# A change to a kernel

A Trainium2 kernel in raw Bass. Each change is traced through the code before it is run; then its result is given, and at the end why.

## The inputs

From the reference program:

~~~python
kernel_name = 'mk_adaln_ffn_d1_seqx_r4_7bb747'
~~~

The reference program's inputs, by name, type and shape:

~~~text
x: float32 [32, 64, 1024]
itok_B_8_3872: int32 [32]
L0_cond_log_dt: float32 [64]
L0_cond_C: float32 [64, 64, 2]
L0_cond_log_A_real: float32 [64, 64]
L0_cond_A_imag: float32 [64, 64]
L0_cond_D: float32 [64]
L0_ffn_gate_w: float32 [16, 1024]
L0_ffn_u: float32 [1792, 1024]
L0_ffn_g: float32 [1792, 1024]
L0_ffn_d: float32 [1024, 1792]
~~~

## The kernel

This version passes the check below. Parts that the changes do not touch are left out, as marked.

~~~python
import math
from contextlib import ExitStack
import concourse.bass as bass
from concourse import mybir
B, H, L = 32, 64, 1024
N = 64
P = 128
E, INTER, K = 16, 112, 2
TOK = B * H
C = L // P
HG = P // B
G = H // HG
LO = 32
SEG = 3 * LO
KROW = L + P
MT = -(-K * TOK // P) + E - 1
# ... lines 17 to 24 left out
ROUND = 1.5 * 2.0**23
# ... lines 26 to 29 left out
Q = 32
MC = MT + 1
R = 4
RY = 8
WB = 6
# ... lines 35 to 42 stand in the diff
    fp32, i32, u32 = mybir.dt.float32, mybir.dt.int32, mybir.dt.uint32
    ALU, ACT, AX = mybir.AluOpType, mybir.ActivationFunctionType, mybir.AxisListType
    ctx = ExitStack()
    with ctx:
        def sb(name, shape, dt=fp32):
            return ctx.enter_context(nc.sbuf_tensor(name, shape, dt))
        def pb(name, shape, dt=fp32):
            return ctx.enter_context(nc.psum_tensor(name, shape, dt))
        def sem(name):
            return ctx.enter_context(nc.semaphore(name))
        k_rows = nc.dram_tensor("k_rows", [H, KROW], fp32)
        y_rows = nc.dram_tensor("y_rows", [TOK, L], fp32).ap()
        early = 3 * WE + WE - 512
        flat = sb("arena", [P, early + H * 2 * LO + 2 * HG * C * B + 2 * C * P + 2 * HG * L])
        at = early
        mag = flat[:, at:at + H * 2 * LO].rearrange("p (h l) -> p h l", h=H)
        at += H * 2 * LO
        u_t = flat[:, at:at + 2 * HG * C * B].rearrange("p (s h n) -> p s h n", s=2, h=HG)
        at += 2 * HG * C * B
        y_t = flat[:, at:at + 2 * C * P].rearrange("p (s h c b) -> p s h c b", s=2, h=HG, c=C)
        at += 2 * C * P
# ... lines 64 to 70 stand in the diff
        tmp = sb("tmp", [P, 24, H])
        tmp_i = sb("tmp_i", [P, 2, H], i32)
        decay = sb("decay", [P, H])
# ... lines 74 to 93 left out
        ident = sb("ident", [P, P])
        gate_w = sb("gate_w", [P, C, Q])
        fold = sb("fold", [P, E])
# ... lines 97 to 100 left out
        iota_row = sb("iota_row", [P, P])
        not_before = sb("not_before", [P, P])
        ones = sb("ones", [P, P])
        token_no = sb("token_no", [P, K * G])
# ... lines 105 to 107 left out
        weight = sb("weight", [P, K, G])
        norm = sb("norm", [P, G])
        expert = sb("expert", [P, K, G])
        chosen = sb("chosen", [P, K, G, E])
        both = sb("both", [P, E, G])
        not_first_a = sb("not_first_a", [P, E, GA])
        not_first_b = sb("not_first_b", [P, E, GB])
        run_a = sb("run_a", [P, E, GA])
        run_b = sb("run_b", [P, E, GB])
        marked = sb("marked", [P, K, G, E])
# ... lines 118 to 123 stand in the diff
        dest_a = sb("dest_a", [P, E, GA])
        dest_b = sb("dest_b", [P, E, GB])
        slot_q = sb("slot_q", [P, K * G])
        named = sb("named", [P, MC])
        shift = sb("shift", [P, MC])
        slot_weight = sb("slot_weight", [P, MC])
        from_row = sb("from_row", [P, MC], i32)
        passed = sb("passed", [P, MC, E])
# ... lines 132 to 135 left out
        landed_at = sb("landed_at", [P, MC])
        enters = sb("enters", [P, MC])
# ... lines 138 to 144 stand in the diff
        hid_t = sb("hid_t", [INTER, 2, P])
        conv_ps = pb("conv_ps", [P, HG, 512])
        k_bank = pb("k_bank", [P, 512])
        k_ps = k_bank[0:LO, 0:HG * LO].rearrange("p (h n) -> p h n", h=HG)
        later_a = k_bank[:, 0:E * GA].rearrange("p (e g) -> p e g", e=E)
# ... lines 150 to 156 stand in the diff
        turn_ps = pb("turn_ps", [P, 3, 512])
        gate_ps = turn_ps[:, 0:2, 0:P]
# ... lines 159 to 163 left out
        ys_cleared = sem("ys_cleared")
# ... lines 165 to 178 left out
        mag_made = sem("mag_made")
# ... lines 180 to 185 left out
        factors_made = sem("factors_made")
        k_made = sem("k_made")
# ... lines 188 to 195 stand in the diff
        log_made = sem("log_made")
        blocks_made = sem("blocks_made")
# ... lines 198 to 200 left out
        fold_made = sem("fold_made")
# ... lines 202 to 205 left out
        spread_made = sem("spread_made")
        spread_exp = sem("spread_exp")
# ... lines 208 to 217 stand in the diff
        enters_made = sem("enters_made")
        weights_ready = sem("weights_ready")
# ... lines 220 to 230 left out
        w_in = [sem(f"w_in{i}") for i in range(WB)]
        gathered = [sem(f"gathered{i}") for i in range(RY)]
        scattered = [sem(f"scattered{i}") for i in range(R)]
# ... lines 234 to 245 left out
        def _(sp):
            sp.dma_start(par[:, :, :], params).then_inc(par_in, 16)
            sp.dma_start(skip_row[:, :], skip).then_inc(par_in, 16)
            sp.dma_start(len_i[:, :], lengths.partition_broadcast(P)).then_inc(len_in, 16)
            sp.dma_start(gate_w[:, :, :], gate_t).then_inc(gate_in, 16)
            for g in range(2):
                sp.dma_start(u_t[:, g, :, :], x_time[:, g * HG:(g + 1) * HG, :]).then_inc(u_in[g], 16)
            def copy_x(q):
                part = slice(q * (TOK // 8), (q + 1) * (TOK // 8))
                sp.dma_start(out[part, :], x_rows[part, :]).then_inc(x_copied, 16)
            sp.wait_ge(ys_cleared, 1)
            sp.dma_start(out[TOK:, :], ys[:, 0, :]).then_inc(spare_out, 16)
            sp.wait_ge(zero_made, 1)
            sp.dma_start(k_rows.ap()[:, 0:P - 1], zero[:, 0:P - 1]).then_inc(pads_out, 16)
            for q in range(6):
                copy_x(q)
            sp.wait_ge(pads_out, 16)
            def load_expert(e):
                s = e % WB
                sp.dma_start(flat[:, s * WE:s * WE + C * GU], gu_t[e]).then_inc(w_in[s], 16)
                sp.dma_start(flat[0:INTER, s * WE + C * GU:(s + 1) * WE], d_t[e]).then_inc(w_in[s], 16)
            for g in range(G):
                p, i = g % 2, g // 2
# ... lines 269 to 296 stand in the diff
            for e in range(WB, E):
                end = sp.value_load(ends_i[0:1, e - WB:e - WB + 1], min_val=1, max_val=MT)
                sp.wait_ge(down_done, end)
                load_expert(e)
                sp.wait_ge(w_in[e % WB], 32 * (e // WB + 1))
                sp.sem_inc(weights_ready, 1)
        @block.gpsimd
        def _(pool):
            made = [0]
            def link(ins):
                made[0] += 1
                ins.then_inc(pool_chain, 1)
                pool.wait_ge(pool_chain, made[0])
# ... lines 310 to 321 left out
            nc.gpsimd.memset(ys[:, 0, :], 0.0).then_inc(ys_cleared, 1)
# ... lines 323 to 337 left out
            def factors(g, p, first):
# ... lines 339 to 342 left out
                nc.gpsimd.tensor_tensor(am[:, p, :, :], wave[:, p, :, 0:LO],
                                        cs_re[:, hs(g)].unsqueeze(2).to_broadcast(bc), ALU.mult).then_inc(am_steps, 1)
                nc.gpsimd.tensor_tensor(am2[:, p, :, :], wave[:, p, :, LO:2 * LO],
                                        cs_im[:, hs(g)].unsqueeze(2).to_broadcast(bc), ALU.mult).then_inc(am_steps, 1)
# ... lines 347 to 351 left out
                nc.gpsimd.tensor_tensor(am[:, p, :, :], am[:, p, :, :], mag[:, hs(g), 0:LO],
                                        ALU.mult).then_inc(factors_made, 1)
            pool.wait_ge(pace_made, 1)
            phases(0, 0, True)
            phases(1, 1, True)
# ... lines 357 to 381 stand in the diff
                nc.gpsimd.indirect_dma_start(
                    out=ys_of[t % RY], out_offset=None, in_=y_rows,
                    in_offset=bass.IndirectOffsetOnAxis(ap=from_row[:, t:t + 1], axis=0),
                    bounds_check=TOK - 1, oob_is_err=False).then_inc(gathered[t % RY], 16)
            def scatter(t):
# ... lines 387 to 391 left out
                for s, count in zip(earlier, counts):
                    pool.wait_ge(scattered[s % R], count)
                nc.gpsimd.indirect_dma_start(
                    out=out, out_offset=bass.IndirectOffsetOnAxis(ap=from_row[:, t:t + 1], axis=0),
                    in_=od[:, t % R, :], in_offset=None, compute_op=ALU.add,
                    bounds_check=TOK - 1, oob_is_err=False).then_inc(scattered[t % R], 16)
# ... lines 398 to 404 stand in the diff
            for s in range(R):
                nc.gpsimd.indirect_dma_start(
                    out=out, out_offset=bass.IndirectOffsetOnAxis(ap=from_row[:, MT:MT + 1], axis=0),
                    in_=od[:, s, :], in_offset=None, compute_op=ALU.add,
                    bounds_check=TOK - 1, oob_is_err=False).then_inc(scattered[s], 16)
            pool.wait_ge(enters_made, R - 1)
            def tiles_of(lo, hi):
# ... lines 412 to 420 left out
                if hi > USUAL:
                    for p in range(R):
                        pool.wait_ge(scattered[p], 16 * ((hi - 1 - p) // R + 2))
            spans(pool, tiles_of)
            for p in range(R):
                pool.wait_ge(scattered[p], 16 * ((USUAL - 1 - p) // R + 2))
        @block.scalar
        def _(act):
            def growth(lo, hi):
                for h in range(lo, hi):
                    last = nc.scalar.activation(mag[:, h, :], steps[:, LO:], ACT.Exp, scale=decay[:, h:h + 1])
                last.then_inc(mag_made, 1)
# ... lines 433 to 438 left out
            def waves(g, p, first):
                act.wait_ge(angle_made, g + 1)
                if not first:
                    act.wait_ge(factors_made, g - 1)
                nc.scalar.activation(wave[:, p, :, :], angle[:, p, :, :], ACT.Sin, scale=TURN).then_inc(wave_made, 1)
            def rows_out(g, p):
                act.wait_ge(blocks_made, g + 1)
                for q in range(P // Q):
                    act.dma_start(bass.AP(y_rows.tensor, g * P * L + q * C * Q, [[L, B], [B * L, HG], [1, C * Q]]),
                                  y_blk[q * Q:(q + 1) * Q, p, :, :]).then_inc(y_stored[p], 16)
            def partials(g, p, first):
                act.wait_ge(gates_done, g + 1)
                if not first:
# ... lines 452 to 459 stand in the diff
                rows_out(p, p)
                partials(p, p, True)
                waves(5 + p, 1 - p, False)
            with act.Fori(1, (G - 6) // 2) as i:
                for p in range(2):
# ... lines 465 to 481 stand in the diff
                    act.wait_ge(gu_done, t - 1)
                nc.scalar.copy(ys_t[:, t % 2, 0:C // 2, :], ytr_ps[:, 0:L // 2].rearrange("p (c n) -> p c n", n=P)
# ... lines 484 to 489 left out
            def weigh_half(t):
                act.wait_ge(down_done, t + 1)
                act.wait_ge(scattered[t % R], 16 * (t // R + 1))
                nc.scalar.mul(od[:, t % R, 0:L // 2], down_ps[:, 0, :], slot_weight[:, t:t + 1]).then_inc(od_act, 1)
# ... lines 494 to 502 left out
            act.wait_ge(lists_made, 1)
            spans(act, tiles_of)
        @block.vector
        def _(dve):
            vec = nc.vector
            made = [0]
            def link(ins):
                made[0] += 1
                ins.then_inc(chain, 1)
                dve.wait_ge(chain, made[0])
            def links(*instructions):
                for ins in instructions:
                    ins.then_inc(chain, 1)
                made[0] += len(instructions)
                dve.wait_ge(chain, made[0])
            def tt(out, a, b, op):
                link(nc.vector.tensor_tensor(out, a, b, op))
            def ts(out, a, s1, s2, op0, op1):
                link(nc.vector.tensor_scalar(out, a, s1, s2, op0, op1))
            def stt(out, a, s, b, op0, op1):
                link(nc.vector.scalar_tensor_tensor(out, a, s, b, op0, op1))
# ... lines 524 to 595 left out
            def kernel_rows(g, p, i, first):
                dve.wait_ge(k_made, g + 1)
                if not first:
                    dve.wait_ge(k_stored[p], 16 * i)
                nc.vector.tensor_copy(k_sb[:, p, :, :], k_ps[:, :, :]).then_inc(k_copied, 1)
# ... lines 601 to 607 stand in the diff
                for h in range(HG):
                    dve.wait_ge(conv_done, g * HG + h + 1)
# ... lines 610 to 615 stand in the diff
                    dve.wait_ge(y_stored[p], 64 * i)
                nc.vector.transpose(y_blk[:, p, :, :].rearrange("p h n -> p (h n)"),
                                    y_t[:, p, :, :, :].rearrange("p h c b -> p (h c b)")).then_inc(blocks_made, 1)
# ... lines 619 to 630 stand in the diff
                links(*[nc.vector.tensor_tensor(chosen[:, k, lo:hi, :],
                                                expert[:, k, lo:hi].unsqueeze(2).to_broadcast([P, n, E]),
                                                iota_row[:, 0:E].unsqueeze(1).to_broadcast([P, n, E]),
# ... lines 634 to 648 stand in the diff
                                            not_first_a[:, :, :].rearrange("p e g -> p (e g)"),
# ... lines 650 to 669 stand in the diff
            for c in range(C):
                last = nc.vector.tensor_scalar(mask_t[:, c, :], len_f[:, :], time_col[:, c:c + 1], None,
                                               ALU.is_gt, ALU.bypass)
            last.then_inc(mask_ready, 1)
# ... lines 674 to 688 left out
            with dve.Fori(1, (G - 4) // 2) as i:
                for p in range(2):
                    kernel_rows(2 * i + 2 + p, p, i + 1, False)
                    outputs(2 * i + p, p, False)
# ... lines 693 to 717 stand in the diff
                                        count_b, 0.0, ALU.mult, ALU.add))
# ... lines 719 to 740 stand in the diff
            link(vec.reduce_sum(total[:, :], spread[:, :, :], AX.X))
            link(vec.reciprocal(total[:, :], total[:, :]))
# ... lines 743 to 756 stand in the diff
            ts(tile_f[:, 1, :], tile_e[:, :], 1.0, None, ALU.add, ALU.bypass)
            ts(tile_f[:, 0, :], tile_e[:, :], 1.0 / WB, -(WB - 1) / (2.0 * WB), ALU.mult, ALU.add)
# ... lines 759 to 772 stand in the diff
                    dve.wait_ge(gu_done, t - 1)
                nc.vector.tensor_copy(ys_t[:, t % 2, C // 2:, :], ytr_ps[:, L // 2:].rearrange("p (c n) -> p c n", n=P)
# ... lines 775 to 786 left out
            def weigh_rest(t):
                dve.wait_ge(down_done, t + 1)
                dve.wait_ge(scattered[t % R], 16 * (t // R + 1))
# ... lines 790 to 803 left out
        def _(pe):
            def products(g, p, first):
                pe.wait_ge(factors_made, g + 1)
                if not first:
                    pe.wait_ge(k_copied, g)
                for h in range(HG):
                    last = nc.tensor.matmul(k_ps[:, h, :], am[:, p, h, :], bm[:, p, h, :], start=True, stop=True)
                last.then_inc(k_made, 1)
            def convolve_channel(g, h, p, first):
                if not first:
                    pe.wait_ge(conv_read, g * HG + h - HG + 1)
                for d in range(C):
                    last = nc.tensor.matmul(conv_ps[:, h, d * B:C * B], toep[:, p, h, d * P:(d + 1) * P],
                                            u_t[:, p, h, 0:(C - d) * B], start=(d == 0), stop=(d == C - 1))
                last.then_inc(conv_done, 1)
            def gates(g, p, first):
# ... lines 820 to 822 left out
                for c in range(C):
                    q = c % (P // Q)
                    last = nc.tensor.matmul(gate_ps[q * Q:(q + 1) * Q, p, :], gate_w[:, c, :], y_t[:, p, :, c, :],
                                            start=(c < P // Q), stop=(c >= C - P // Q))
                last.then_inc(gates_done, 1)
            def route(g, p, first):
# ... lines 829 to 831 left out
                nc.tensor.matmul(logit_ps, parts[:, p, :], fold[:, :], start=True, stop=True
                                 ).then_inc(logits_done, 1)
# ... lines 834 to 840 stand in the diff
                    if g == 1 and h == 0:
                        pe.wait_ge(fold_made, 1)
                        gates(0, 0, True)
                    if g == 1 and h == 2:
                        route(0, 0, True)
# ... lines 846 to 860 stand in the diff
                        route(g - 1, 1 - p, False)
            def stay_awake(n, bank):
                for _ in range(n):
                    nc.tensor.matmul(bank, ones[:, :], ones[:, :], start=True, stop=True)
            pe.wait_ge(gate_in, 16)
            pe.wait_ge(consts_made, 1)
# ... lines 867 to 876 stand in the diff
            products(5, 1, False)
            convolve(3, 1, 1)
            products(6, 0, False)
            with pe.Fori(2, (G - 4) // 2) as i:
                for p in range(2):
# ... lines 882 to 909 stand in the diff
                for c in range(C):
# ... lines 911 to 918 stand in the diff
                for c in range(C):
                    last = nc.tensor.transpose(ytr_ps[:, c * P:(c + 1) * P], ys_of[t % RY][:, c * P:(c + 1) * P],
                                               ident[:, :])
                last.then_inc(turned, 1)
            def down(t):
# ... lines 924 to 927 left out
                for n in range(2):
                    last = nc.tensor.matmul(down_ps[:, n, :], hid_t[:, t % 2, :],
                                            flat[0:INTER, bass.ds(bufs[t] * WE + C * GU + n * (L // 2), L // 2)],
                                            start=True, stop=True)
                last.then_inc(down_done, 1)
            def turn_hidden(t):
                pe.wait_ge(hid_made, t + 1)
                nc.tensor.transpose(hid_ps, hid[:, t % 2, :], ident[:, :]).then_inc(hid_turned, 1)
            def tiles_of(lo, hi):
                turn(lo)
                if lo == 0:
# ... lines 939 to 947 stand in the diff
                down(hi - 1)
            spans(pe, tiles_of)
def kernel(x, itok_B_8_3872, L0_cond_log_dt, L0_cond_C, L0_cond_log_A_real, L0_cond_A_imag, L0_cond_D,
# ... lines 951 to 972 left out
    ins = [nc.dram_tensor(name, a.shape, mybir.dt.from_np(a.dtype), kind="ExternalInput").ap()
# ... lines 974 to 978 left out
~~~

## The check

Each version is built for the chip and then run in the instruction-level simulator with its race detector on. The run must end, and the outputs must be finite and agree with the reference within bounds. A version can fail by a data race, a semaphore race, a deadlock, NaN or inf, wrong values, a read of memory that it has not written, or a refusal by the build. The simulator fills memory that was never written with NaN and refuses most reads of bytes that still belong to an earlier tile. The race detector takes semaphore waits and drains, with what follows from them, as order. Queue order serves between TensorE's matmuls and transposes, except in the row-tile case below; on another engine it does not order a compute instruction's write after an earlier compute instruction's read, whatever the distance. It also counts as data races, when nothing orders them, two engines on one PSUM bank and 32-partition quadrant, reads included; two matmuls from different row tiles of one tiling mode into one bank and quadrant; and two Pool instructions in which different Q7 cores both read or both write the same 16 partitions, the cores being counted from each operand's start partition. A wait on an engine's compute instruction covers its earlier compute instructions. Most reads of SBUF or PSUM bytes last written under another tensor's name are refused, padding included.

## Change 1, to the kernel above

~~~diff
--- before.py
+++ after.py
@@ -35,8 +35,11 @@
 WE = C * GU + L
 USUAL = LEAST + E // 2
 SPANS = ((0, USUAL), (USUAL, USUAL + 4), (USUAL + 4, MT))
-GA = G - 3
+GA = G - 4
 GB = G - GA
+HALF = GA // 2
+COLS = tuple((k * G + g, 0) for k in range(K) for g in range(GA)) + tuple(
+    (k * G + g, 1) for k in range(K) for g in range(GA, G))
 NONE = 4 * K * TOK
 HALF_DOWN = (P - 1) / (2.0 * P)
 def build(nc, x_time, x_rows, lengths, params, skip, gate_t, gu_t, d_t, out):
@@ -64,7 +67,12 @@
         toep = flat[:, at:at + 2 * HG * L].rearrange("p (s h l) -> p s h l", s=2, h=HG)
         od = flat[:, at:at + R * L].rearrange("p (s n) -> p s n", s=R)
         ys_more = flat[:, at + R * L:at + 2 * R * L].rearrange("p (s n) -> p s n", s=R)
-        slot_tile = flat[:, at:at + 2 * K * G * MC].rearrange("p (j n) -> p j n", j=K * G)
+        slot_hot = flat[:, at:at + K * G * MC].rearrange("p (j n) -> p j n", j=K * G)
+        at += K * G * MC
+        hot_weight = flat[:, at:at + K * G * MC].rearrange("p (j n) -> p j n", j=K * G)
+        at += K * G * MC
+        hot_token = flat[:, at:at + K * GB * MC].rearrange("p (j n) -> p j n", j=K * GB)
+        row_token = flat[:, early:early + K * G * P].rearrange("p (j r) -> p j r", j=K * G)
         par = sb("par", [P, 5, H])
         LOGDT, LOGA, AIM, CRE, CIM = range(5)
         skip_row = sb("skip_row", [1, H])
@@ -118,6 +126,8 @@
         tile_off = sb("tile_off", [P, K * G])
         rank = sb("rank", [P, K, G])
         rank_q = sb("rank_q", [P, K, G])
+        halves = sb("halves", [P, 2, P])
+        fold_tiles = sb("fold_tiles", [P, MC])
         tiles = sb("tiles", [P, E])
         ends = sb("ends", [P, E])
         starts = sb("starts", [P, E])
@@ -138,7 +148,7 @@
         waits_i = sb("waits_i", [P, R - 1, MC], i32)
         ys = sb("ys", [P, RY - R, L])
         slot_row = ys[:, :, :].rearrange("p s n -> p (s n)").rearrange("p (j r) -> p j r", j=K * G)
-        ys_of = [ys[:, s, :] for s in range(RY - R)] + [ys_more[:, s, :] for s in range(R)]
+        ys_of = [ys_more[:, s, :] for s in range(R)] + [ys[:, s, :] for s in range(RY - R)]
         ys_t = sb("ys_t", [P, 2, C, P])
         silu = sb("silu", [P, 2, INTER])
         hid = sb("hid", [P, 2, INTER])
@@ -150,7 +160,9 @@
         count_a = k_bank[:, E * GA:2 * E * GA]
         later_b = conv_ps[:, 0, 0:E * GB].rearrange("p (e g) -> p e g", e=E)
         count_b = conv_ps[:, 1, 0:E * GB]
-        table_ps = conv_ps[:, 2, 0:2 * MC]
+        halves_ps = (conv_ps[:, 2, 0:P], conv_ps[:, 3, 0:P])
+        token_ps = conv_ps[:, 0, 0:MC]
+        weight_ps = conv_ps[:, 1, 0:MC]
         down_ps = conv_ps[:, 0:2, :]
         gu_ps = conv_ps[:, 2, 0:GU]
         hid_ps = conv_ps[0:INTER, 3, 0:P]
@@ -188,8 +200,7 @@
         k_copied = sem("k_copied")
         k_added = sem("k_added")
         k_stored = [sem(f"k_stored{i}") for i in range(2)]
-        toep_in = [sem(f"toep_in{i}") for i in range(2)]
-        toep_first = [[sem(f"toep_first{p}_{h}") for h in range(HG)] for p in range(2)]
+        toep_in = [[sem(f"toep_in{p}_{h}") for h in range(HG)] for p in range(2)]
         u_in = [sem(f"u_in{i}") for i in range(2)]
         conv_done = sem("conv_done")
         conv_read = sem("conv_read")
@@ -208,10 +219,17 @@
         chosen_made = sem("chosen_made")
         counted = sem("counted")
         hot_made = sem("hot_made")
+        weighted = sem("weighted")
+        late_tokens = sem("late_tokens")
         rows_made = sem("rows_made")
+        row_tokens = sem("row_tokens")
         ranks_begun = sem("ranks_begun")
+        tables_begun = sem("tables_begun")
+        halves_summed = [sem(f"halves_summed{i}") for i in range(2)]
+        halves_copied = [sem(f"halves_copied{i}") for i in range(2)]
         sources_made = sem("sources_made")
-        table_made = sem("table_made")
+        tokens_out = sem("tokens_out")
+        weights_out = sem("weights_out")
         lists_made = sem("lists_made")
         experts_made = sem("experts_made")
         ends_made = sem("ends_made")
@@ -269,28 +287,25 @@
                 sp.wait_ge(k_added, g + 1)
                 sp.dma_start(bass.AP(k_rows, g * HG * KROW + P - 1, [[LO, LO], [KROW, HG], [1, LO]]),
                              k_sb[:, p, :, :]).then_inc(k_stored[p], 16)
-                if g >= 2:
-                    sp.wait_ge(conv_done, (g - 1) * HG)
-                    sp.dma_start(u_t[:, p, :, :], x_time[:, g * HG:(g + 1) * HG, :]).then_inc(u_in[p], 16)
                 sp.wait_ge(k_stored[p], 16 * (i + 1))
-                if g < 2:
-                    for h in range(HG):
-                        sp.dma_start(toep[:, p, h, :], bass.AP(k_rows, (g * HG + h) * KROW, [[1, P], [1, L]])
-                                     ).then_inc(toep_first[p][h], 16)
-                else:
-                    sp.dma_start(toep[:, p, :, :], bass.AP(k_rows, g * HG * KROW, [[1, P], [KROW, HG], [1, L]])
-                                 ).then_inc(toep_in[p], 16)
+                for h in range(HG):
+                    if g >= 2:
+                        sp.wait_ge(conv_done, (g - 2) * HG + h + 1)
+                        sp.dma_start(u_t[:, p, h, :], x_time[:, g * HG + h, :]).then_inc(toep_in[p][h], 16)
+                    sp.dma_start(toep[:, p, h, :], bass.AP(k_rows, (g * HG + h) * KROW, [[1, P], [1, L]])
+                                 ).then_inc(toep_in[p][h], 16)
             for e in range(3):
                 load_expert(e)
             for q in range(6, 8):
                 copy_x(q)
-            sp.wait_ge(factors_made, G)
-            load_expert(3)
-            load_expert(4)
-            sp.wait_ge(conv_done, G * HG)
-            load_expert(5)
-            for e in range(WB):
-                sp.wait_ge(w_in[e % WB], 32)
+            for e in range(3):
+                sp.wait_ge(w_in[e], 32)
+                sp.sem_inc(weights_ready, 1)
+            sp.wait_ge(tokens_out, 1)
+            for e in range(3, WB):
+                load_expert(e)
+            for e in range(3, WB):
+                sp.wait_ge(w_in[e], 32)
                 sp.sem_inc(weights_ready, 1)
             sp.wait_ge(ends_made, 1)
             sp.wait_ge(lists_made, 1)
@@ -357,25 +372,34 @@
             link(nc.gpsimd.tensor_tensor(tmp[:, 22, :], tmp[:, 5, :], tmp[:, 5, :], ALU.mult))
             link(nc.gpsimd.tensor_tensor(tmp[:, 23, :], par[:, AIM, :], par[:, AIM, :], ALU.mult))
             nc.gpsimd.tensor_tensor(tmp[:, 22, :], tmp[:, 22, :], tmp[:, 23, :], ALU.add).then_inc(square_made, 1)
+            link(nc.gpsimd.tensor_tensor(fold[:, :], ident[:, 0:E], ident[:, Q:Q + E], ALU.add))
+            link(nc.gpsimd.tensor_tensor(fold[:, :], fold[:, :], ident[:, 2 * Q:2 * Q + E], ALU.add))
+            nc.gpsimd.tensor_tensor(fold[:, :], fold[:, :], ident[:, 3 * Q:3 * Q + E], ALU.add).then_inc(fold_made, 1)
+            nc.gpsimd.tensor_tensor(fold_tiles[:, :], ident[:, 0:MC], ident[:, P // 2:P // 2 + MC], ALU.add)
+            nc.gpsimd.memset(halves[:, :, :], 0.0)
+            nc.gpsimd.memset(not_first_a[:, :, :], 1.0)
+            link(nc.gpsimd.memset(not_first_b[:, :, :], 1.0))
+            nc.gpsimd.memset(not_first_a[:, :, 0:1], 0.0).then_inc(starts_marked, 1)
+            nc.gpsimd.memset(not_first_b[:, :, 0:1], 0.0).then_inc(starts_marked, 1)
+            nc.gpsimd.memset(ys[:, 1:, :], 0.0).then_inc(ys_cleared, 1)
             pool.wait_ge(coef_made, 2)
             pool.wait_ge(mag_made, 1)
             for p in range(2):
                 factors(p, p, True)
                 phases(2 + p, p, False)
-            link(nc.gpsimd.tensor_tensor(fold[:, :], ident[:, 0:E], ident[:, Q:Q + E], ALU.add))
-            link(nc.gpsimd.tensor_tensor(fold[:, :], fold[:, :], ident[:, 2 * Q:2 * Q + E], ALU.add))
-            nc.gpsimd.tensor_tensor(fold[:, :], fold[:, :], ident[:, 3 * Q:3 * Q + E], ALU.add).then_inc(fold_made, 1)
-            nc.gpsimd.memset(not_first_a[:, :, :], 1.0)
-            link(nc.gpsimd.memset(not_first_b[:, :, :], 1.0))
-            nc.gpsimd.memset(not_first_a[:, :, 0:1], 0.0).then_inc(starts_marked, 1)
-            nc.gpsimd.memset(not_first_b[:, :, 0:1], 0.0).then_inc(starts_marked, 1)
-            pool.wait_ge(mag_made, 2)
+            pool.wait_ge(mag_made, 3)
             with pool.Fori(1, G // 2 - 1) as i:
                 for p in range(2):
                     factors(2 * i + p, p, False)
                     phases(2 * i + 2 + p, p, False)
             for p in range(2):
                 factors(G - 2 + p, p, False)
+            pool.wait_ge(hot_made, 2 * K)
+            for k in range(K):
+                js = slice(k * G + GA, (k + 1) * G)
+                nc.gpsimd.tensor_tensor(hot_token[:, k * GB:(k + 1) * GB, :], slot_hot[:, js, :],
+                                        token_no[:, js].unsqueeze(2).to_broadcast([P, GB, MC]),
+                                        ALU.mult).then_inc(late_tokens, 1)
             def gather(t):
                 if t >= RY:
                     pool.wait_ge(turned, t - RY + 1)
@@ -398,7 +422,10 @@
             pool.wait_ge(sources_made, 1)
             for p in range(2):
                 pool.wait_ge(y_stored[p], 64 * (G // 2))
-            for t in range(RY):
+            for t in range(R):
+                gather(t)
+            pool.wait_ge(weights_out, 1)
+            for t in range(R, RY):
                 gather(t)
             pool.wait_ge(x_copied, 8 * 16)
             pool.wait_ge(spare_out, 16)
@@ -452,8 +479,9 @@
                     act.wait_ge(logits_done, g - 1)
                 nc.scalar.copy(parts[:, p, :], gate_ps[:, p, :]).then_inc(parts_made, 1)
             waves(0, 0, True)
-            growth(2 * HG, H)
+            growth(2 * HG, 10 * HG)
             waves(1, 1, True)
+            growth(10 * HG, H)
             for g in range(2, 5):
                 waves(g, g % 2, False)
             for p in range(2):
@@ -465,17 +493,32 @@
                     rows_out(2 * i + p, p)
                     partials(2 * i + p, p, False)
                     waves(2 * i + 5 + p, 1 - p, False)
+            def token_rows(q):
+                k, lo = q // 2, (q % 2) * HALF
+                act.wait_ge(rows_made, q + 1)
+                for j in range(k * G + lo, k * G + lo + HALF):
+                    last = nc.scalar.mul(row_token[:, j, :], slot_row[:, j, :], token_no[:, j:j + 1])
+                last.then_inc(row_tokens, 1)
             for g in range(G - 6, G - 1):
                 rows_out(g, g % 2)
                 partials(g, g % 2, False)
                 if g + 5 < G:
                     waves(g + 5, (g + 5) % 2, False)
+            act.wait_ge(factors_made, G)
+            for q in range(3):
+                token_rows(q)
             partials(G - 1, (G - 1) % 2, False)
+            token_rows(3)
             act.wait_ge(spread_made, 2)
             nc.scalar.activation(spread[:, :, :], spread[:, :, :], ACT.Exp)
             nc.scalar.activation(top2[:, :, :], top2[:, :, :], ACT.Exp).then_inc(spread_exp, 1)
             rows_out(G - 1, (G - 1) % 2)
             nc.scalar.activation(silu[:, 0, 0:1], len_f[:, 0:1], ACT.Silu)
+            act.wait_ge(starts_marked, 2)
+            for n in range(2):
+                act.wait_ge(halves_summed[n], 1)
+                for part in (slice(0, MC), slice(P // 2, P // 2 + MC)):
+                    nc.scalar.copy(halves[part, n, :], halves_ps[n][part, :]).then_inc(halves_copied[n], 1)
             def turn_half(t):
                 act.wait_ge(turned, t + 1)
                 if t >= 2:
@@ -601,7 +644,7 @@
                 dve.wait_ge(k_copied, g + 1)
                 nc.vector.tensor_tensor(k_sb[0:1, p, :, 0], k_sb[0:1, p, :, 0], skip_row[0:1, hs(g)],
                                         ALU.add).then_inc(k_added, 1)
-            def outputs(g, p, first):
+            def outputs(g, p, first, between=(None,) * HG):
                 if not first:
                     dve.wait_ge(gates_done, g - 1)
                     dve.wait_ge(blocks_made, g - 1)
@@ -610,6 +653,8 @@
                     nc.vector.tensor_tensor(y_t[:, p, h, :, :],
                                             conv_ps[:, h, 0:C * B].rearrange("p (c b) -> p c b", c=C),
                                             mask_t[:, :, :], ALU.mult).then_inc(conv_read, 1)
+                    if between[h]:
+                        between[h]()
             def block_rows(g, p, i, first):
                 dve.wait_ge(conv_read, g * HG + HG)
                 if not first:
@@ -619,12 +664,14 @@
             def router(g, p):
                 dve.wait_ge(logits_done, g + 1)
                 nc.vector.tensor_copy(logits[:, bass.ds(g, 1), :], logit_ps).then_inc(log_made, 1)
-            def choose(lo, hi):
+            def best(lo, hi):
                 for g in range(lo, hi):
                     nc.vector.max(top_v[:, g, :], logits[:, g, :]).then_inc(top_found, 1)
+            def best_at(lo, hi):
                 dve.wait_ge(top_found, hi)
                 for g in range(lo, hi):
                     nc.vector.max_index(top_i[:, g, :], top_v[:, g, :], logits[:, g, :]).then_inc(top_made, 1)
+            def choose(lo, hi):
                 dve.wait_ge(top_made, hi)
                 n = hi - lo
                 link(nc.vector.tensor_copy(expert[:, :, lo:hi], top_i[:, lo:hi, 0:K].rearrange("p g k -> p k g")))
@@ -634,15 +681,26 @@
                                                 ALU.is_equal) for k in range(K)])
                 nc.vector.tensor_tensor(both[:, :, lo:hi].rearrange("p e g -> p g e"), chosen[:, 0, lo:hi, :],
                                         chosen[:, 1, lo:hi, :], ALU.add).then_inc(chosen_made, 1)
+            def spreads(lo, hi):
+                n = hi - lo
                 tt(spread[:, lo:hi, :], logits[:, lo:hi, :], top_v[:, lo:hi, 0:1].to_broadcast([P, n, E]), ALU.subtract)
                 nc.vector.tensor_tensor(top2[:, :, lo:hi], top_v[:, lo:hi, 0:K].rearrange("p g k -> p k g"),
                                         top_v[:, lo:hi, 0].unsqueeze(1).to_broadcast([P, K, n]),
                                         ALU.subtract).then_inc(spread_made, 1)
-            def marks(of, dest, groups):
-                return [vec.tensor_tensor(marked[:, k, groups, :], of[:, k, groups, :],
+            def marks(dest, groups):
+                return [vec.tensor_tensor(marked[:, k, groups, :], chosen[:, k, groups, :],
                                           dest[:, :, :].rearrange("p e g -> p g e"), ALU.mult) for k in range(K)]
+            def within_tile(groups):
+                ts(rank_q[:, :, groups], rank[:, :, groups], 1.0 / P, -HALF_DOWN, ALU.mult, ALU.add)
+                ts(rank_q[:, :, groups], rank_q[:, :, groups], ROUND, ROUND, ALU.add, ALU.subtract)
+                stt(rank[:, :, groups], rank_q[:, :, groups], -float(P), rank[:, :, groups], ALU.mult, ALU.add)
+            def rows_of(k, lo, hi):
+                dim = [P, hi - lo, P]
+                vec.tensor_tensor(slot_row[:, k * G + lo:k * G + hi, :],
+                                  rank[:, k, lo:hi].unsqueeze(2).to_broadcast(dim),
+                                  iota_row[:, :].unsqueeze(1).to_broadcast(dim), ALU.is_equal).then_inc(rows_made, 1)
+            early_groups, late_groups = slice(0, GA), slice(GA, G)
             def early_ranks():
-                early = slice(0, GA)
                 dve.wait_ge(starts_marked, 2)
                 dve.wait_ge(counted, 1)
                 link(vec.tensor_tensor_scan(run_a[:, :, :].rearrange("p e g -> p (e g)"),
@@ -650,20 +708,16 @@
                                             count_a, 0.0, ALU.mult, ALU.add))
                 tt(dest_a[:, :, :], run_a[:, :, :], later_a, ALU.add)
                 dve.sem_inc(ranks_begun, 1)
-                links(*marks(chosen, dest_a, early))
-                link(vec.reduce_sum(rank[:, :, early], marked[:, :, early, :], AX.X))
-                ts(rank_q[:, :, early], rank[:, :, early], 1.0 / P, -HALF_DOWN, ALU.mult, ALU.add)
-                ts(rank_q[:, :, early], rank_q[:, :, early], ROUND, ROUND, ALU.add, ALU.subtract)
-                stt(rank[:, :, early], rank_q[:, :, early], -float(P), rank[:, :, early], ALU.mult, ALU.add)
-            def rows_of(k, lo, hi):
-                dim = [P, hi - lo, P]
-                vec.tensor_tensor(slot_row[:, k * G + lo:k * G + hi, :],
-                                  rank[:, k, lo:hi].unsqueeze(2).to_broadcast(dim),
-                                  iota_row[:, :].unsqueeze(1).to_broadcast(dim), ALU.is_equal).then_inc(rows_made, 1)
-            def early_rows(k):
+                links(*marks(dest_a, early_groups))
+            def early_rows():
                 dve.wait_ge(spare_out, 16)
-                rows_of(k, 0, GA // 2)
-                rows_of(k, GA // 2, GA)
+                dve.wait_ge(ys_cleared, 2)
+                link(vec.reduce_sum(rank[:, :, early_groups], marked[:, :, early_groups, :], AX.X))
+                within_tile(early_groups)
+                rows_of(0, 0, HALF)
+            def more_rows():
+                rows_of(0, HALF, GA)
+                rows_of(1, 0, HALF)
             dve.wait_ge(len_in, 16)
             dve.wait_ge(consts_made, 1)
             link(nc.vector.tensor_copy(len_f[:, :], len_i[:, :]))
@@ -693,25 +747,29 @@
                     block_rows(2 * i + p, p, i, False)
                     router(2 * i + p - 1, 1 - p)
                     angles(2 * i + 4 + p, p, False)
+            between = {
+                G - 4: (None,) * HG,
+                G - 3: (lambda: best(0, GA), lambda: best_at(0, HALF), lambda: best_at(HALF, GA), None),
+                G - 2: (lambda: choose(0, GA), lambda: spreads(0, GA), None, None),
+                G - 1: (early_ranks, early_rows, more_rows, None),
+            }
             for g in range(G - 4, G):
                 if g + 2 < G:
                     kernel_rows(g + 2, g % 2, (g + 2) // 2, False)
-                if g == G - 2:
+                if g == G - 3:
                     dve.wait_ge(log_made, GA)
-                    choose(0, GA)
-                outputs(g, g % 2, False)
+                outputs(g, g % 2, False, between[g])
                 if g + 1 < G:
                     block_rows(g, g % 2, g // 2, False)
                 router(g - 1, (g - 1) % 2)
-                if g == G - 2:
-                    early_ranks()
-                    early_rows(0)
-            early_rows(1)
+            rows_of(1, HALF, GA)
             router(G - 1, (G - 1) % 2)
             dve.wait_ge(log_made, G)
+            best(GA, G)
+            best_at(GA, G)
             choose(GA, G)
+            spreads(GA, G)
             block_rows(G - 1, (G - 1) % 2, (G - 1) // 2, False)
-            late = slice(GA, G)
             dve.wait_ge(counted, 2)
             link(vec.tensor_tensor_scan(run_b[:, :, :].rearrange("p e g -> p (e g)"),
                                         not_first_b[:, :, :].rearrange("p e g -> p (e g)"),
@@ -719,22 +777,33 @@
             tt(run_b[:, :, :], run_b[:, :, :], run_a[:, :, GA - 1:GA].to_broadcast([P, E, GB]), ALU.add)
             links(vec.tensor_scalar(tiles[:, :], run_b[:, :, GB - 1], 1.0 / P, HALF_DOWN, ALU.mult, ALU.add),
                   vec.tensor_tensor(dest_b[:, :, :], run_b[:, :, :], later_b, ALU.add))
+            dve.sem_inc(ranks_begun, 1)
             links(vec.tensor_scalar(tiles[:, :], tiles[:, :], ROUND, ROUND, ALU.add, ALU.subtract),
-                  *marks(chosen, dest_b, late))
+                  *marks(dest_b, late_groups))
             links(vec.tensor_scalar(tiles[:, :], tiles[:, :], 1.0, None, ALU.max, ALU.bypass),
-                  vec.reduce_sum(rank[:, :, late], marked[:, :, late, :], AX.X))
+                  vec.reduce_sum(rank[:, :, late_groups], marked[:, :, late_groups, :], AX.X))
             links(vec.tensor_tensor_scan(ends[:, :], ones[:, 0:E], tiles[:, :], 0.0, ALU.mult, ALU.add),
-                  vec.tensor_scalar(rank_q[:, :, late], rank[:, :, late], 1.0 / P, -HALF_DOWN, ALU.mult, ALU.add))
+                  vec.tensor_scalar(rank_q[:, :, late_groups], rank[:, :, late_groups], 1.0 / P, -HALF_DOWN,
+                                    ALU.mult, ALU.add))
             vec.tensor_copy(ends_i[:, :], ends[:, :]).then_inc(ends_made, 1)
             links(vec.tensor_tensor(starts[:, :], ends[:, :], tiles[:, :], ALU.subtract),
-                  vec.tensor_scalar(rank_q[:, :, late], rank_q[:, :, late], ROUND, ROUND, ALU.add, ALU.subtract))
+                  vec.tensor_scalar(rank_q[:, :, late_groups], rank_q[:, :, late_groups], ROUND, ROUND,
+                                    ALU.add, ALU.subtract))
             flat_marked = marked[:, :, :, :].rearrange("p k g e -> p (k g) e")
             links(vec.tensor_tensor(flat_marked, chosen[:, :, :, :].rearrange("p k g e -> p (k g) e"),
                                     starts[:, :].unsqueeze(1).to_broadcast([P, K * G, E]), ALU.mult),
-                  vec.scalar_tensor_tensor(rank[:, :, late], rank_q[:, :, late], -float(P), rank[:, :, late],
-                                           ALU.mult, ALU.add))
+                  vec.scalar_tensor_tensor(rank[:, :, late_groups], rank_q[:, :, late_groups], -float(P),
+                                           rank[:, :, late_groups], ALU.mult, ALU.add))
             link(vec.reduce_sum(tile_off[:, :], flat_marked, AX.X))
             tt(slot_q[:, :], tile_off[:, :], rank_q[:, :, :].rearrange("p k g -> p (k g)"), ALU.add)
+            def hot_of(k, lo, hi):
+                js, dim = slice(k * G + lo, k * G + hi), [P, hi - lo, MC]
+                vec.tensor_tensor(slot_hot[:, js, :], slot_q[:, js].unsqueeze(2).to_broadcast(dim),
+                                  iota_row[:, 0:MC].unsqueeze(1).to_broadcast(dim), ALU.is_equal).then_inc(hot_made, 1)
+            for k in range(K):
+                hot_of(k, 0, GA)
+            for k in range(K):
+                hot_of(k, GA, G)
             for k in range(K):
                 rows_of(k, GA, G)
             dve.wait_ge(spread_exp, 1)
@@ -743,14 +812,20 @@
             tt(weight[:, :, :], top2[:, :, :], total[:, :].unsqueeze(1).to_broadcast([P, K, G]), ALU.mult)
             tt(norm[:, :], weight[:, 0, :], weight[:, 1, :], ALU.add)
             link(vec.reciprocal(norm[:, :], norm[:, :]))
-            tt(weight[:, :, :], weight[:, :, :], norm[:, :].unsqueeze(1).to_broadcast([P, K, G]), ALU.mult)
+            links(vec.tensor_tensor(weight[:, :, :], weight[:, :, :], norm[:, :].unsqueeze(1).to_broadcast([P, K, G]),
+                                    ALU.mult),
+                  vec.tensor_tensor(passed[:, :, :], iota_row[:, 0:MC].unsqueeze(2).to_broadcast([P, MC, E]),
+                                    ends[:, :].unsqueeze(1).to_broadcast([P, MC, E]), ALU.is_ge))
+            dve.wait_ge(tokens_out, 1)
+            ts(shift[:, :], token_ps, 0.0, float(NONE), ALU.is_equal, ALU.mult)
+            stt(named[:, :], token_ps, -1.0, shift[:, :], ALU.add, ALU.add)
+            nc.vector.tensor_copy(from_row[:, :], named[:, :]).then_inc(sources_made, 1)
+            dve.wait_ge(hot_made, 2 * K)
             weights = weight[:, :, :].rearrange("p k g -> p (k g)")
-            for j in range(K * G):
-                for n, values in enumerate((token_no, weights)):
-                    vec.tensor_scalar(slot_tile[:, j, n * MC:(n + 1) * MC], iota_row[:, 0:MC], slot_q[:, j:j + 1],
-                                      values[:, j:j + 1], ALU.is_equal, ALU.mult).then_inc(hot_made, 1)
-            tt(passed[:, :, :], iota_row[:, 0:MC].unsqueeze(2).to_broadcast([P, MC, E]),
-               ends[:, :].unsqueeze(1).to_broadcast([P, MC, E]), ALU.is_ge)
+            for k in range(K):
+                js = slice(k * G, (k + 1) * G)
+                vec.tensor_tensor(hot_weight[:, js, :], slot_hot[:, js, :],
+                                  weights[:, js].unsqueeze(2).to_broadcast([P, G, MC]), ALU.mult).then_inc(weighted, 1)
             link(nc.vector.reduce_sum(tile_f[:, 1, :], passed[:, :, :], AX.X))
             links(vec.tensor_scalar(tile_e[:, :], tile_f[:, 1, :], float(E - 1), None, ALU.min, ALU.bypass),
                   vec.tensor_tensor(enters[:, 1:], tile_f[:, 1, 1:], tile_f[:, 1, 0:MC - 1], ALU.subtract))
@@ -759,14 +834,11 @@
             ts(tile_f[:, 0, :], tile_f[:, 0, :], ROUND, ROUND, ALU.add, ALU.subtract)
             stt(tile_f[:, 0, :], tile_f[:, 0, :], -float(WB), tile_e[:, :], ALU.mult, ALU.add)
             nc.vector.tensor_copy(tile_i[:, :, :], tile_f[:, :, :]).then_inc(experts_made, 1)
+            dve.wait_ge(weights_out, 1)
+            nc.vector.tensor_copy(slot_weight[:, :], weight_ps).then_inc(lists_made, 1)
             for k in range(1, R):
                 vec.scalar_tensor_tensor(waits_i[:, k - 1, k:], enters[:, k:], 16.0, landed_at[:, 0:MC - k],
                                          ALU.mult, ALU.add).then_inc(enters_made, 1)
-            dve.wait_ge(table_made, 1)
-            ts(shift[:, :], table_ps[:, 0:MC], 0.0, float(NONE), ALU.is_equal, ALU.mult)
-            stt(named[:, :], table_ps[:, 0:MC], -1.0, shift[:, :], ALU.add, ALU.add)
-            nc.vector.tensor_copy(from_row[:, :], named[:, :]).then_inc(sources_made, 1)
-            nc.vector.tensor_copy(slot_weight[:, :], table_ps[:, MC:]).then_inc(lists_made, 1)
             def turn_rest(t):
                 dve.wait_ge(turned, t + 1)
                 if t >= 2:
@@ -834,7 +906,7 @@
             def convolve_first(g, between):
                 pe.wait_ge(u_in[g], 16)
                 for h in range(HG):
-                    pe.wait_ge(toep_first[g][h], 16)
+                    pe.wait_ge(toep_in[g][h], 16)
                     convolve_channel(g, h, g, g == 0)
                     if h == 0:
                         between()
@@ -846,15 +918,14 @@
             def count_tokens(later, count, groups):
                 nc.tensor.matmul(later, not_before[:, :], both[:, :, groups], start=True, stop=True)
                 nc.tensor.matmul(count, ones[:, :], both[:, :, groups], start=True, stop=True).then_inc(counted, 1)
-            def convolve(g, p, i, second=False, early=False):
-                pe.wait_ge(u_in[p], 16 * (i + 1))
-                pe.wait_ge(toep_in[p], 16 * i)
+            def convolve(g, p, i, second=False, counting=False):
                 for h in range(HG):
-                    convolve_channel(g, h, p, False)
-                    if h == 1 and early:
+                    if h == 3 and counting:
                         pe.wait_ge(chosen_made, 1)
                         pe.wait_ge(k_copied, G)
                         count_tokens(later_a, count_a, slice(0, GA))
+                    pe.wait_ge(toep_in[p][h], 32 * i + 16)
+                    convolve_channel(g, h, p, False)
                     if h == 0:
                         gates(g - 1, 1 - p, second)
                     if h == 2:
@@ -867,10 +938,11 @@
             pe.wait_ge(coef_made, 2)
             stay_awake(4, turn_ps[:, 2, 0:P])
             products(0, 0, True)
-            stay_awake(21, turn_ps[:, 2, 0:P])
-            convolve_first(0, lambda: products(1, 1, False))
-            for g in range(2, 4):
-                products(g, g % 2, False)
+            stay_awake(14, turn_ps[:, 2, 0:P])
+            products(1, 1, False)
+            stay_awake(7, turn_ps[:, 2, 0:P])
+            convolve_first(0, lambda: products(2, 0, False))
+            products(3, 1, False)
             convolve_first(1, lambda: None)
             products(4, 0, False)
             convolve(2, 0, 1, True)
@@ -882,28 +954,48 @@
                     convolve(2 * i + p, p, i)
                     products(2 * i + 3 + p, 1 - p, False)
             for g in range(G - 4, G):
-                convolve(g, g % 2, g // 2, early=g == G - 2)
+                convolve(g, g % 2, g // 2, counting=g == G - 2)
                 if g + 3 < G:
                     products(g + 3, (g + 3) % 2, False)
             gates(G - 1, (G - 1) % 2, False)
             route(G - 1, (G - 1) % 2, False)
             pe.wait_ge(ranks_begun, 1)
-            stay_awake(5, k_bank[:, 0:P])
+            stay_awake(6, k_bank[:, 0:P])
             pe.wait_ge(chosen_made, 2)
             count_tokens(later_b, count_b, slice(GA, G))
-            stay_awake(18, k_bank[:, 0:P])
-            pe.wait_ge(rows_made, 3 * K)
+            stay_awake(24, k_bank[:, 0:P])
+            def half_table(n, j, hot, row, first, last):
+                part = slice((j % 2) * (P // 2), (j % 2) * (P // 2) + MC)
+                return nc.tensor.matmul(halves_ps[n][part, :], hot, row, start=first, stop=last)
+            last_two = K * G - 2
+            for n, (j, late) in enumerate(COLS):
+                if late:
+                    pe.wait_ge(late_tokens, j // G + 1)
+                    pe.wait_ge(rows_made, 2 * K + j // G + 1)
+                    hot, row = hot_token[:, (j // G) * GB + j % G - GA, :], slot_row[:, j, :]
+                else:
+                    pe.wait_ge(hot_made, j // G + 1)
+                    pe.wait_ge(row_tokens, 2 * (j // G) + (j % G) // HALF + 1)
+                    hot, row = slot_hot[:, j, :], row_token[:, j, :]
+                last = half_table(0, j, hot, row, n < 2, n >= last_two)
+            last.then_inc(halves_summed[0], 1)
+            stay_awake(2, k_bank[:, 0:P])
+            pe.wait_ge(halves_copied[0], 2)
+            pe.wait_ge(ranks_begun, 2)
+            nc.tensor.matmul(token_ps, halves[:, 0, :], fold_tiles[:, :], start=True, stop=True).then_inc(tokens_out, 1)
+            stay_awake(4, k_bank[:, 0:P])
             for j in range(K * G):
-                pe.wait_ge(hot_made, 2 * (j + 1))
-                last = nc.tensor.matmul(table_ps, slot_row[:, j, :], slot_tile[:, j, :],
-                                        start=(j == 0), stop=(j == K * G - 1))
-            last.then_inc(table_made, 1)
-            stay_awake(18, k_bank[:, 0:P])
+                pe.wait_ge(weighted, j // G + 1)
+                last = half_table(1, j, hot_weight[:, j, :], slot_row[:, j, :], j < 2, j >= last_two)
+            last.then_inc(halves_summed[1], 1)
+            pe.wait_ge(halves_copied[1], 2)
+            nc.tensor.matmul(weight_ps, halves[:, 1, :], fold_tiles[:, :], start=True, stop=True).then_inc(weights_out, 1)
+            stay_awake(4, k_bank[:, 0:P])
             bufs, needs = {}, {}
             def look_up(t):
                 bufs[t] = pe.value_load(tile_i[0:1, 0, t:t + 1], min_val=0, max_val=WB - 1)
                 needs[t] = pe.value_load(tile_i[0:1, 1, t:t + 1], min_val=1, max_val=E)
-            def gate_up(t, hi):
+            def gate_up(t):
                 pe.wait_ge(weights_ready, needs[t])
                 pe.wait_ge(yst_act, t + 1)
                 pe.wait_ge(yst_dve, t + 1)
@@ -911,8 +1003,6 @@
                     last = nc.tensor.matmul(gu_ps, ys_t[:, t % 2, c, :],
                                             flat[:, bass.ds(bufs[t] * WE + c * GU, GU)],
                                             start=(c == 0), stop=(c == C - 1))
-                    if c == 2 and t + 1 < hi:
-                        look_up(t + 1)
                 last.then_inc(gu_done, 1)
             def turn(t):
                 pe.wait_ge(gathered[t % RY], 16 * (t // RY + 1))
@@ -939,9 +1029,10 @@
                     pe.wait_ge(experts_made, 1)
                 look_up(lo)
                 for t in range(lo, hi):
-                    gate_up(t, hi)
+                    gate_up(t)
                     if t + 1 < hi:
                         turn(t + 1)
+                        look_up(t + 1)
                     if t > lo:
                         down(t - 1)
                     turn_hidden(t)
~~~

### Trace

1. Hunks in order.
 - Constants: GA 13→12, new HALF and COLS.
 - Arena: slot_hot, hot_weight, hot_token and row_token replace slot_tile.
 - New `halves` and `fold_tiles`; `ys_of` reordered.
 - PSUM: halves_ps (conv banks 2, 3), token_ps (bank 0), weight_ps (bank 1).
 - Semaphores: toep_in per [p][h]; weighted, late_tokens, row_tokens, tables_begun (unused), halves_*, tokens_out, weights_out.
 - SP: per-channel u and toep loads; experts 3..5 moved behind tokens_out.
 - Pool: constants moved up, new memsets, mag_made 3, late tokens, gathers split.
 - ACT: growth split, token_rows, halves copies.
 - DVE: choose/best/spreads split and interleaved; hot_of; weights.
 - PE: start reordered, count moved to h==3, tables in halves, look_up moved.

2. Numbers. G=16, GA=12, GB=4, HALF=6, MT=32+15=47, MC=48. WE=8·224+1024=2816 (GU being 2·INTER, as the layout implies). early=4·2816−512=10752. mag is 10752..14848, u_t 14848..16896, y_t to 18944, then toep for 8192 columns from `at`. slot_hot is at..1536, hot_weight ..3072, hot_token ..3456 (relative), all inside od (0..4096); ys_more is 4096..8192. row_token is 32·128=4096 columns, exactly over mag. None of the new views overlaps ys_more.

3. Does row_token overwrite mag while it is read? ACT runs `act.wait_ge(factors_made, G)` first, and the sixteenth increment sits on Pool's last use of mag. ACT's own mag writes precede that through mag_made. Expert 3 occupies 8448..11264 and experts 4 and 5 run to 16896, over row_token and u_t; SP loads them after `sp.wait_ge(tokens_out, 1)`, which comes after every PE read of row_token and after the convolutions. Experts 0..2 end at 8448. No overlap in time.

4. SP loads. For g<2 each toep_in[p][h] receives 16; for g≥2 the u and toep DMAs give 32. PE waits `32 * i + 16`: g=2, i=1 gives 48 = 16+32; g=8, i=4 gives 144 = 16+4·32; g=15, i=7 gives 240. Can the next group's increments meet a wait early? SP first waits `conv_done, (g - 2) * HG + h + 1`, so the previous wait was passed and the channel's matmuls are finished. Both DMAs must land to reach the total. The same wait guards the overwrites of u_t[:, p, h] and toep[:, p, h].

5. Start of PE: products(0), products(1) (k_copied 1), conv channel 0, products(2) (factors_made 3, k_copied 2). Could DVE be in outputs(0) before kernel_rows(1)? Those DVE lines (674 to 688) are left out, so this cannot be decided. On Pool, factors(2) needs mag_made 3; ACT reaches the third growth after waves(1), and waves(2) needs factors_made 1. No cycle is printed.

6. Interleaving on DVE. outputs(13): log_made 12 is met since router(11) ran in iteration 12; best, then best_at at 6 and 12. outputs(14), after h=0: choose raises chosen_made to 1. PE convolve(14) waits for that before h=3, while DVE needed only channel 0. PE also needs k_copied 16, given by kernel_rows(15) in iteration 13. outputs(15), after h=0: early_ranks needs counted 1, already issued by PE. No circular wait.

7. ACT: token_rows(0..2) need rows_made 1, 2, 3, all made inside outputs(15). partials(15) then needs PE gates(15), which follows convolve(15). token_rows(3) needs the fourth increment, made by `rows_of(1, HALF, GA)` before router(15), so it does not depend on partials(15). Then spread_made 2 comes from spreads(GA, G). This closes too.

8. Table matmuls. COLS gives j=0..11, 16..27, 12..15, 28..31. `n < 2` selects j=0 and 1, one per parity; `n >= 30` selects j=30 and 31. Outputs go to partitions 0..47 and 64..111, quadrants {0,1} and {2,3}. Do the two open groups clear each other's bits? By the PSUM page of the Trainium skill, a first_mm clears only the quadrants written, rounded up to 32: 48 becomes 64. They are independent. All 128 rows feed each matmul, so no two row tiles meet.

9. Waits of that loop: hot_made 1 and 2 for the early halves; row_tokens 1..4 in the order DVE and ACT make them; late_tokens 1, 2 and rows_made 5, 6. Pool waits hot_made 4 before hot_token. Each matches its writer. The second table waits `weighted`, and rows_made 6 was already seen. Writes of slot_hot over toep slot 0 follow DVE's conv_done waits.

10. halves: rows 48..63 and 112..127 are read by the folding matmul. Pool's memset covers the whole tensor, and ACT waits starts_marked 2, issued later on Pool. fold_tiles precedes the same increments, and PE sees it through halves_copied. ACT copies only the written 0..47 and 64..111. The fold gives token_ps[r, tile] = halves[tile] + halves[64+tile]: the right sum and orientation.

11. Banks. DVE reads later_b (bank 0) and count_b (bank 1) while PE may write bank 2: apart. token_ps reuses bank 0 after `ranks_begun, 2`, incremented after both reads were waited for. weight_ps in bank 1 comes later. ACT's copies of banks 2 and 3 finish before PE passes halves_copied. Is weight_ps still being read when down writes bank 1? gate_up waits yst_dve, which follows DVE's slot_weight copy. k_bank: stay_awake follows ranks_begun 1, after later_a was read. No conflict.

12. ys. slot_row covers all 4·1024 columns. `early_rows` waits spare_out 16 and ys_cleared 2, ordering it after both memsets and the spare DMA. Gathers 0..3 go to ys_more (toep slot 1, finished); 4..7 go to ys after weights_out, after the last slot_row read. Rows skipped as out of bounds keep finite values under the same tensor name. The dummy scatters read od only after weights_out, so no table write is in flight.

13. Operands. Pool touches only SBUF; each DVE instruction reads one PSUM input (`token_ps` with `shift`). Partition starts are 0 and 64. look_up(t+1) precedes gate_up(t+1), and bufs[t-1] remains for down. Growth is 1216 bytes per partition for halves and fold_tiles; the total cannot be formed.

14. Forecast. No printed line leads to a failure. The riskiest new access is row_token over mag and the weight buffers, closed by `act.wait_ge(factors_made, G)` and `sp.wait_ge(tokens_out, 1)`. The residue is the hidden DVE order at the start and the hidden space total. The version should pass.

Verdict before the run: it passes the check (chance of passing: 82 in 100).

### Result

The version passed the check.

## Why change 1 passed

A near version failed with a data race:

~~~text
RaceCondition: Single-core race (core 0)
READ(ys) without proper synchronization with prior op WRITE(ys) that updates gathered0 to 16, but this READ only waited on gathered0 >= 0. The prior op is SDMA packets on SWDGE queue 0 (qPoolDynamic) engines 0,1,2,3,4,5,6,7,8,9,10,11,12,13,14,15 (#0 on engine 0).
Prior Instruction I-658 :  PL DMACopy out=[dt.float32@ys_set:[[4096, 128], [1, 1024]]] in=[dt.float32@y_rows_set:[[1024, 2048], [1, 1024]], dt.int32@from_row_set:[[48, 128], [1, 1]], R[Pool_val_2047_656]] queue=qPoolDynamic mode=Copy oob_is_err=False cce_op=AluOpType.bypass single_packet=False ant_dge_precooked=False  update:S[gathered0]+=16
[cut]
~~~

From that version to this one:

~~~diff
--- before.py
+++ after.py
@@ -149,5 +149,5 @@
         ys = sb("ys", [P, RY - R, L])
         slot_row = ys[:, :, :].rearrange("p s n -> p (s n)").rearrange("p (j r) -> p j r", j=K * G)
-        ys_of = [ys[:, s, :] for s in range(RY - R)] + [ys_more[:, s, :] for s in range(R)]
+        ys_of = [ys_more[:, s, :] for s in range(R)] + [ys[:, s, :] for s in range(RY - R)]
         ys_t = sb("ys_t", [P, 2, C, P])
         silu = sb("silu", [P, 2, INTER])
@@ -423,7 +423,9 @@
             for p in range(2):
                 pool.wait_ge(y_stored[p], 64 * (G // 2))
-            for t in range(RY):
+            for t in range(R):
                 gather(t)
             pool.wait_ge(weights_out, 1)
+            for t in range(R, RY):
+                gather(t)
             pool.wait_ge(x_copied, 8 * 16)
             pool.wait_ge(spare_out, 16)
~~~

The new order publishes sources early. `sources_made` now follows `tokens_out`, while PE still has the second table to build, whose matmuls read `slot_row[:, j, :]`. `slot_row` is a view of `ys`, so a gather into `ys` in that interval overwrites live data.

This version keeps them apart in two ways, one for each four gathers. `ys_of` puts `ys_more[:, s, :]` first, so gathers 0 to 3 land in the finished second half of `toep`. Gathers 4 to 7, the ones into `ys`, come after `pool.wait_ge(weights_out, 1)`; that increment sits on a PE matmul behind every `slot_row` read.

The near version had `ys` first and issued all eight gathers before that wait. Its message names instruction I-658, a `DMACopy` into `ys_set` with 1024 columns updating `gathered0`: gather 0. The READ of `ys` is not identified. It is likely a PE matmul of the weight table, which waits on `weighted` and on no gather.

The old kernel had `ys` first too, but one table gave both results, and `sources_made` followed `table_made`, behind all reads.

The deciding rule comes from the check: semaphore waits and what follows from them make order. The message applies it. On a chip (not run) the gather could replace one-hot rows before they are read, giving wrong weights.

The trace in hindsight. The forecast was right. Step 12 decided it: gathers 0..3 go to `ys_more`, and 4..7 to `ys` "after weights_out, after the last slot_row read". The near run shows that this was the tight place, although step 14 named the `row_token` overlay as the riskiest access.

No conclusion is false. Step 11 lets PE write bank 2 while DVE reads `later_b` and `count_b`; that cannot happen, since the first table matmul waits on `hot_made`, which follows both reads. Recounted: 4096 columns of `slot_row`, six `rows_made` increments, 240 for group 15, 1216 bytes of growth.

Step 5 rested on left-out DVE lines and step 13 on an unformed space total. The pass settles both for this build and simulation, not for a chip.

To carry over. When a change publishes gather indices before all tables are built, check every gather destination for buffers that the remaining table matmuls still read under another view, and find the wait that follows their last read.
